# A change to a kernel

A Trainium2 kernel in Tile for eight cores. Each change is traced through the code before it is run; then its result is given, and at the end why.

## The inputs

From the reference program:

~~~python
kernel_name = 'mk_flamingo_gated_d1_seqx_r4_0ad9af'
~~~

The reference program's inputs, by name, type and shape, before any split over the cores:

~~~text
x: bfloat16 [64, 128, 256]
ctx_1024: bfloat16 [64, 128, 256]
g_xattn: bfloat16 [1]
g_ffn: bfloat16 [1]
L0_xattn_Wq: bfloat16 [256, 256]
L0_xattn_bq: bfloat16 [256]
L0_xattn_Wk: bfloat16 [256, 256]
L0_xattn_bk: bfloat16 [256]
L0_xattn_Wv: bfloat16 [256, 256]
L0_xattn_bv: bfloat16 [256]
L0_xattn_Wo: bfloat16 [256, 256]
L0_xattn_bo: bfloat16 [256]
L0_ffn_router_w1: bfloat16 [256, 128]
L0_ffn_router_w2: bfloat16 [128, 16]
L0_ffn_w1: bfloat16 [16, 256, 512]
L0_ffn_w2: bfloat16 [16, 256, 512]
L0_ffn_w3: bfloat16 [16, 512, 256]
~~~

## The kernel

This version passes the check below.

~~~python
import numpy as np
import concourse.bass as bass
from concourse import mybir
from concourse.libnrt import PhysicalAddress, get_dma_mask_from_physical, logical_to_physical_core_id
BF = mybir.dt.bfloat16
FP16 = mybir.dt.float16
F32 = mybir.dt.float32
ACTF = mybir.ActivationFunctionType
OP = mybir.AluOpType
ET = mybir.EngineType
NB = 8
HB = 4
NE = 16
G = 2
GT = G * 128
CAP = 64
NEG = -3.0e38
def input_shard_spec():
    ax = ("core_a", "core_b", "hbm")
    return {"x": (ax, None, None), "ctx_1024": (ax, None, None)}
def _consts():
    t = np.arange(128, dtype=np.float64)
    inv = 1.0 / 10000.0 ** (np.arange(0, 16, 2) / 16.0)
    r = np.arange(128)
    rr = r % 32
    i = rr % 16
    ang = t[None, :] * inv[i % 8][:, None]
    tab = np.where((rr < 16)[:, None], np.cos(ang), np.sin(ang))
    same = (r[:, None] // 32) == (r[None, :] // 32)
    m = same & ((r[:, None] % 16) == (r[None, :] % 16))
    e = np.eye(128, dtype=np.float32)
    f = np.concatenate([tab, tab * 0.25, m], axis=1).astype(np.float32)
    h = np.concatenate([np.broadcast_to(np.arange(128), (128, 128)), np.broadcast_to(np.arange(1, 65), (128, 64)), r[:, None]], axis=1).astype(np.float32)
    return e, f, h
LAT = {"PE": 210, "ACT": 190, "DVE": 130, "POOL": 110}
class Plan:
    def __init__(self, banks=8, fill=None):
        self.steps, self.index, self.banks, self.fill = [], {}, banks, fill
    def add(self, name, eng, dur, fn, deps=(), acq=0, rel=(), tail=0):
        self.index[name] = len(self.steps)
        self.steps.append(dict(name=name, eng=eng, dur=dur, fn=fn, deps=tuple(deps), acq=acq, rel=tuple(rel), tail=tail))
    def order(self):
        n = len(self.steps)
        steps = self.steps
        succ = [[] for _ in range(n)]
        for i, st in enumerate(steps):
            st["di"] = [self.index[d] for d in st["deps"]]
            for d in st["di"]:
                succ[d].append(i)
        bl = [0.0] * n
        for i in reversed(range(n)):
            st = steps[i]
            bl[i] = st["dur"] + max([st["tail"]] + [bl[k] + LAT[st["eng"]] for k in succ[i]])
        holders = {}
        for i, st in enumerate(steps):
            for r in st["rel"]:
                holders.setdefault(self.index[r], set()).add(i)
        done, start, engt = [None] * n, [None] * n, {}
        self.fills = []
        free, releases, t = self.banks, [], 0.0
        pending = set(range(n))
        while pending:
            free += sum(c for rt, c in releases if rt <= t)
            releases = [r for r in releases if r[0] > t]
            for i in sorted((i for i in pending if all(done[d] is not None for d in steps[i]["di"])), key=lambda i: -bl[i]):
                st = steps[i]
                if engt.get(st["eng"], 0.0) > t or free < st["acq"]:
                    continue
                if any(done[d] + (LAT[steps[d]["eng"]] if (steps[d]["eng"] != st["eng"] or st["eng"] == "DVE") else 0) > t for d in st["di"]):
                    continue
                free -= st["acq"]
                start[i], done[i] = t, t + st["dur"]
                engt[st["eng"]] = done[i]
                pending.discard(i)
                for h, hs in holders.items():
                    if i in hs and all(done[k] is not None for k in hs):
                        releases.append((max(done[k] for k in hs) + 150, steps[h]["acq"]))
            if self.fill and engt.get("PE", 0.0) <= t:
                self.fills.append(t)
                engt["PE"] = t + 140
            t += 10.0
            assert t < 1e6
        return sorted(range(n), key=lambda i: (start[i], i)), start, done
    def emit(self):
        idx, start, _ = self.order()
        todo = [(start[i], self.steps[i]["fn"]) for i in idx] + [(t, self.fill) for t in self.fills]
        for _, fn in sorted(todo, key=lambda x: x[0]):
            fn()
def kernel(tc, ins, outs):
    nc = tc.nc
    out = outs[0]
    ec, fc, hc = _consts()
    ec_d = nc.inline_tensor(ec, name="econst")
    fc_d = nc.inline_tensor(fc, name="fconst")
    hc_d = nc.inline_tensor(hc, name="hconst")
    with (
        tc.sbuf_pool(name="const", bufs=1) as cp,
        tc.sbuf_pool(name="wts", bufs=1) as wp,
        tc.sbuf_pool(name="io", bufs=1) as iop,
        tc.sbuf_pool(name="work", bufs=2) as wk,
    ):
        apc = tc.sbuf_pool(name="attn", bufs=2)
        ap = apc.__enter__()
        ppc = tc.psum_pool(name="psa", bufs=8)
        pp = [ppc.__enter__(), None]
        BUFS = {"S": 3, "pj": 2, "ov": 2, "tk": 1}
        def ps(tag, dt=F32):
            n = 512 if dt == F32 else 1024
            if pp[1] is None:
                return pp[0].tile([128, n], dt, name="psb", tag="psb", bufs=8)
            return pp[1].tile([128, n], dt, name="ps" + tag, tag=tag, bufs=BUFS[tag])
        x_sb = iop.tile([128, NB, 256], BF, name="x_sb")
        c_sb = ap.tile([128, NB, 256], BF, name="c_sb", bufs=1)
        xd, cd = ins["x"], ins["ctx_1024"]
        ect = ap.tile([128, 128], F32, name="ect", bufs=1)
        fct = ap.tile([128, 384], F32, name="fct", bufs=1)
        hct = ap.tile([128, 193], F32, name="hct", bufs=1)
        wn = {nm: ap.tile([128, 2, 256], BF, name=f"wn_{nm}", bufs=1) for nm in "qkvo"}
        rows = ap.tile([1, 4, 256], BF, name="rows", bufs=1)
        gr = cp.tile([1, 2], BF, name="gr")
        def ldx(q, dst, src, b):
            q.dma_start(out=dst[:, b:b + G], in_=src[b:b + G].rearrange("b t d -> t b d"))
        def ldw(q, nm):
            q.dma_start(out=wn[nm][:], in_=ins[f"L0_xattn_W{nm}"][:, :].rearrange("(c p) d -> p c d", p=128))
        def ldr(q, j):
            q.dma_start(out=rows[:, j], in_=ins["L0_xattn_" + ("bq", "bk", "bv", "bo")[j]][:].unsqueeze(0))
        nc.sync.dma_start(out=ect[:], in_=ec_d[:, :])
        ldr(nc.gpsimd, 1)
        ldr(nc.gpsimd, 0)
        ldw(nc.scalar, "k")
        ldx(nc.sync, x_sb, xd, 0)
        ldw(nc.scalar, "q")
        ldx(nc.sync, c_sb, cd, 0)
        nc.scalar.dma_start(out=fct[:], in_=fc_d[:, :])
        ones_r = cp.tile([1, 128], BF, name="ones_r")
        nc.vector.memset(ones_r[:], 1.0)
        nhalf = cp.tile([128, 2], F32, name="nhalf")
        nc.vector.memset(nhalf[:], -0.5)
        wz = cp.tile([128, 256], BF, name="wz")
        nc.vector.memset(wz[:], 0.0)
        wps = ps("S")
        def keep_warm(n=1):
            for _ in range(n):
                nc.tensor.matmul(wps[:, 0:256], lhsT=wz[:, 0:128], rhs=wz[:], start=True, stop=True)
        keep_warm(12)
        warm = cp.tile([1, 1], F32, name="warm")
        nc.scalar.activation(warm[:], nhalf[0:1, 0:1], ACTF.Tanh)
        ldw(nc.sync, "v")
        ldw(nc.sync, "o")
        ldr(nc.gpsimd, 2)
        ldr(nc.gpsimd, 3)
        nc.gpsimd.dma_start(out=gr[:, 0:1], in_=ins["g_xattn"][:].unsqueeze(0))
        nc.gpsimd.dma_start(out=gr[:, 1:2], in_=ins["g_ffn"][:].unsqueeze(0))
        for b0 in (2, 4, 6):
            ldx(nc.sync, x_sb, xd, b0)
        for b0 in (2, 4, 6):
            ldx(nc.sync, c_sb, cd, b0)
        nc.sync.dma_start(out=hct[:], in_=hc_d[:, :])
        rw1 = cp.tile([128, 2, 128], BF, name="rw1")
        nc.sync.dma_start(out=rw1[:], in_=ins["L0_ffn_router_w1"][:, :].rearrange("(c p) d -> p c d", p=128))
        rw2 = cp.tile([128, 16], BF, name="rw2")
        nc.sync.dma_start(out=rw2[:], in_=ins["L0_ffn_router_w2"][:, :])
        w1s, w2s, w3s = [], [], []
        for e in range(NE):
            a = wp.tile([128, 2, 512], BF, name=f"w1_{e}")
            b = wp.tile([128, 2, 512], BF, name=f"w2_{e}")
            c = wp.tile([128, 4, 256], BF, name=f"w3_{e}")
            nc.sync.dma_start(out=a[:], in_=ins["L0_ffn_w1"][e].rearrange("(c p) f -> p c f", p=128))
            nc.sync.dma_start(out=b[:], in_=ins["L0_ffn_w2"][e].rearrange("(c p) f -> p c f", p=128))
            nc.sync.dma_start(out=c[:], in_=ins["L0_ffn_w3"][e].rearrange("(c p) d -> p c d", p=128))
            w1s.append(a); w2s.append(b); w3s.append(c)
        tabk = fct[:, 0:128]
        tabq = fct[:, 128:256]
        pidx_t = cp.tile([128, 1], F32, name="pidx")
        pidx = pidx_t[:]
        ident = cp.tile([128, 128], BF, name="ident")
        identh = cp.tile([128, 128], FP16, name="identh")
        mt = cp.tile([128, 128], BF, name="mt")
        itok = cp.tile([128, 128], BF, name="itok")
        iotc = cp.tile([128, 64], BF, name="iotc")
        nc.vector.tensor_copy(ident[:], ect[:])
        def lnstats(srcs):
            n = len(srcs)
            mv = wk.tile([128, 2, 2], F32, name="bmv", tag="bmv", bufs=6)
            rs = wk.tile([128, 2], F32, name="brs", tag="brs", bufs=6)
            ve = wk.tile([128, 2], F32, name="bve", tag="bve", bufs=6)
            for j, src in enumerate(srcs):
                st = wk.tile([128, 6], F32, name="bst", tag="bst", bufs=8)
                nc.vector.bn_stats(st[:], src)
                nc.vector.bn_aggr(mv[:, j], st[:])
            nc.gpsimd.tensor_scalar(ve[:, 0:n], mv[:, 0:n, 1], 1e-5, None, OP.add)
            nc.gpsimd.tensor_tensor(rs[:, 0:n], ve[:, 0:n], nhalf[:, 0:n], OP.pow)
            return mv, rs
        xn = ap.tile([128, NB, 256], FP16, name="xn", bufs=1)
        def xln(grp):
            mv, rs = lnstats([x_sb[:, G * grp + j] for j in range(G)])
            for j in range(G):
                b = G * grp + j
                nc.vector.tensor_scalar(xn[:, b], x_sb[:, b], mv[:, j, 0:1], rs[:, j:j + 1], OP.subtract, OP.mult)
        def add_xln(pl, g):
            T = {}
            def st():
                T["mv"] = wk.tile([128, 2, 2], F32, name="bmv", tag="bmv", bufs=6)
                sts = []
                for j in range(G):
                    q = wk.tile([128, 6], F32, name="bst", tag="bst", bufs=8)
                    nc.vector.bn_stats(q[:], x_sb[:, G * g + j])
                    sts.append(q)
                for j in range(G):
                    nc.vector.bn_aggr(T["mv"][:, j], sts[j][:])
            def pw():
                T["rs"] = wk.tile([128, 2], F32, name="brs", tag="brs", bufs=6)
                ve = wk.tile([128, 2], F32, name="bve", tag="bve", bufs=6)
                nc.gpsimd.tensor_scalar(ve[:], T["mv"][:, :, 1], 1e-5, None, OP.add)
                nc.gpsimd.tensor_tensor(T["rs"][:], ve[:], nhalf[:], OP.pow)
            def nm():
                for j in range(G):
                    b = G * g + j
                    nc.vector.tensor_scalar(xn[:, b], x_sb[:, b], T["mv"][:, j, 0:1], T["rs"][:, j:j + 1], OP.subtract, OP.mult)
            pl.add(f"XS{g}", "DVE", 820, st)
            pl.add(f"XP{g}", "POOL", 950, pw, [f"XS{g}"])
            pl.add(f"XN{g}", "DVE", 512, nm, [f"XP{g}"])
        xln(0)
        nc.vector.tensor_copy(identh[:], ect[:])
        def wtrans(nm):
            t = ps("S", BF)
            v = t[:, 0:512].rearrange("p (c e) -> p c e", c=2)
            for e2 in range(2):
                for dc in range(2):
                    nc.tensor.transpose(v[:, dc, e2 * 128:(e2 + 1) * 128], wn[nm][:, e2, dc * 128:(dc + 1) * 128], ident[:])
            return v
        waug = {}
        for nm in ("k", "q"):
            v = wtrans(nm).rearrange("p c (h i) -> p (c h) i", i=16)
            wa = cp.tile([128, 2, 512], BF, name=f"waug_{nm}")
            wv = wa[:].rearrange("p c (h i) -> p (c h) i", i=32)
            nc.vector.tensor_copy(wv[:, :, 0:16], v)
            nc.scalar.mul(wv[:, :, 16:24], v[:, :, 8:16], -1.0)
            nc.scalar.copy(wv[:, :, 24:32], v[:, :, 0:8])
            waug[nm] = wa
        nc.vector.tensor_copy(mt[:], fct[:, 256:384])
        raug = ap.tile([1, 2, 512], BF, name="raug", bufs=1)
        for j in (1, 0):
            rv = raug[:, j].rearrange("p (h i) -> p h i", i=32)
            sv = rows[:, j].rearrange("p (h i) -> p h i", i=16)
            nc.vector.tensor_copy(rv[:, :, 0:16], sv)
            nc.vector.tensor_scalar(rv[:, :, 16:24], sv[:, :, 8:16], -1.0, None, OP.mult)
            nc.vector.tensor_copy(rv[:, :, 24:32], sv[:, :, 0:8])
        bps = ps("ov")
        for j in (1, 0):
            for m in range(4):
                nc.tensor.matmul(bps[:, 4 * j + m:4 * j + m + 1], lhsT=raug[:, j, m * 128:(m + 1) * 128], rhs=ones_r[:, 0:1], start=True, stop=True)
        bcol = cp.tile([128, 12], F32, name="bcol")
        nc.vector.tensor_copy(bcol[:, 0:8], bps[:, 0:8])
        wvT = cp.tile([128, 2, 256], BF, name="wvT")
        nc.scalar.copy(wvT[:], wtrans("v"))
        woT = cp.tile([128, 2, 256], BF, name="woT")
        wo_ps = wtrans("o")
        bp2 = ps("ov")
        for c in range(2):
            nc.tensor.matmul(bp2[:, 8 + c:9 + c], lhsT=rows[:, 2, c * 128:(c + 1) * 128], rhs=ones_r[:, 0:1], start=True, stop=True)
        nc.tensor.matmul(bp2[:, 10:12], lhsT=ones_r[:], rhs=gr[:], start=True, stop=True)
        nc.vector.tensor_copy(bcol[:, 8:12], bp2[:, 8:12])
        tg = cp.tile([128, 2], F32, name="tg")
        nc.scalar.activation(tg[:], bcol[:, 10:12], ACTF.Tanh)
        nc.scalar.mul(woT[:], wo_ps, tg[:, 0:1])
        bvc = cp.tile([128, 2], BF, name="bvc")
        nc.vector.tensor_copy(bvc[:], bcol[:, 8:10])
        tgbo = cp.tile([1, 256], BF, name="tgbo")
        def add_consts(pl):
            T = {}
            def bo():
                T["b"] = ps("ov")
                for c in range(2):
                    nc.tensor.matmul(T["b"][0:1, 0:256], lhsT=bvc[:, c:c + 1], rhs=woT[:, c], start=(c == 0), stop=(c == 1))
            def be():
                nc.vector.scalar_tensor_tensor(tgbo[:], rows[:, 3], tg[0:1, 0:1], T["b"][0:1, 0:256], OP.mult, OP.add)
            pl.add("LA", "PE", 280, bo, ["k00"], acq=1)
            pl.add("LB", "DVE", 390, be, ["LA"], rel=["LA"])
            pl.add("LC", "POOL", 1400, later_consts, ["XP3"])
        ones64 = cp.tile([32, 128], F32, name="ones64")
        v_all = ap.tile([128, 4, 16, 17], BF, name="v_all", bufs=1)
        rw2p = cp.tile([128, G, 32], BF, name="rw2p")
        nc.gpsimd.memset(v_all[:, :, :, 16:17], 1.0)
        nc.gpsimd.memset(ones64[:], 1.0)
        nc.gpsimd.memset(rw2p[:], 0.0)
        def later_consts():
            nc.gpsimd.tensor_copy(pidx, hct[:, 192:193])
            nc.gpsimd.tensor_copy(itok[:], hct[:, 0:128])
            nc.gpsimd.tensor_copy(iotc[:], hct[:, 128:192])
            for b in range(G):
                nc.gpsimd.tensor_copy(rw2p[:, b, 16 * b:16 * b + 16], rw2[:])
        x1 = iop.tile([128, NB, 256], F32, name="x1")
        h16 = iop.tile([128, NB, 256], FP16, name="h16")
        zr = iop.tile([128, NB, 16], F32, name="zr")
        B = {}
        def add_proj(pl, g):
            b0 = g * G
            T = {}
            def tr(dt, key, src, idm):
                def f():
                    t = ps("pj", dt)
                    v = t[:, 0:512].rearrange("p (c j t) -> p c j t", c=2, j=G)
                    for j in range(G):
                        for c in range(2):
                            nc.tensor.transpose(v[:, c, j], src[:, b0 + j, c * 128:(c + 1) * 128], idm[:])
                    T[key] = v
                return f
            def ev(key, dt):
                def f():
                    d = ap.tile([128, 2, G, 128], dt, name=key, tag=key)
                    nc.vector.tensor_copy(d[:], T[key])
                    B[key, g] = d
                return f
            prev = g - 2
            pl.add(f"Tc{g}", "PE", 270, tr(BF, "cT", c_sb, ident), acq=1)
            pl.add(f"Tce{g}", "DVE", 331, ev("cT", BF), [f"Tc{g}"] + ([f"V{prev}"] if prev >= 0 else []), rel=[f"Tc{g}"])
            pl.add(f"Tx{g}", "PE", 270, tr(FP16, "xnT", xn, identh), [f"XN{g}"] if g else [], acq=1)
            pl.add(f"Txe{g}", "DVE", 331, ev("xnT", FP16), [f"Tx{g}"] + ([f"q{m}{prev}" for m in range(4)] if prev >= 0 else []), rel=[f"Tx{g}"])
            def bufs():
                if ("qab", g) not in B:
                    B["qab", g] = ap.tile([128, 4, G, 128], BF, name="qab", tag="qab")
                    B["kab", g] = ap.tile([128, 4, G, 128], BF, name="kab", tag="kab")
                    B["kr", g] = ap.tile([128, 4, G, 128], BF, name="kr", tag="kr")
            def mm(nm, key, m):
                def f():
                    t = ps("pj")
                    for c in range(2):
                        nc.tensor.matmul(t[:, 0:GT], lhsT=waug[nm][:, c, m * 128:(m + 1) * 128], rhs=B[key, g][:, c].rearrange("p b t -> p (b t)"), start=(c == 0), stop=(c == 1))
                    T[nm, m] = t
                return f
            def rope(nm, m):
                def f():
                    bufs()
                    tab, bc = (tabk, 4) if nm == "k" else (tabq, 0)
                    nc.vector.scalar_tensor_tensor(B[nm + "ab", g][:, m], T[nm, m][:, 0:GT].rearrange("p (b t) -> p b t", b=G), bcol[:, bc + m:bc + m + 1], tab.unsqueeze(1).broadcast_to([128, G, 128]), OP.add, OP.mult)
                return f
            def ropea(m):
                def f():
                    kb = ap.tile([128, G, 128], F32, name="kb", tag="kb", bufs=2)
                    nc.scalar.activation(kb[:].rearrange("p b t -> p (b t)"), T["k", m][:, 0:GT], ACTF.Identity, bias=bcol[:, 4 + m:5 + m])
                    T["kb", m] = kb
                return f
            def ropep(m):
                def f():
                    bufs()
                    nc.gpsimd.tensor_tensor(B["kab", g][:, m], T["kb", m][:], tabk.unsqueeze(1).broadcast_to([128, G, 128]), OP.mult)
                return f
            pq = [f"S{b}{h}" for b in (2 * prev, 2 * prev + 1) for h in range(2)] if prev >= 0 else []
            for m in range(4):
                pl.add(f"k{m}{g}", "PE", 262, mm("k", "cT", m), [f"Tce{g}"], acq=1)
                if m % 2 == 0 and g > 0:
                    pl.add(f"ka{m}{g}", "ACT", 360, ropea(m), [f"k{m}{g}"] , rel=[f"k{m}{g}"])
                    pl.add(f"ke{m}{g}", "POOL", 690, ropep(m), [f"ka{m}{g}"] + pq)
                else:
                    pl.add(f"ke{m}{g}", "DVE", 400, rope("k", m), [f"k{m}{g}"] + pq, rel=[f"k{m}{g}"])
                pl.add(f"q{m}{g}", "PE", 262, mm("q", "xnT", m), [f"Txe{g}"], acq=1)
                pl.add(f"qe{m}{g}", "DVE", 400, rope("q", m), [f"q{m}{g}"] + pq, rel=[f"q{m}{g}"])
            def krm(h):
                def f():
                    t = ps("pj")
                    nc.tensor.matmul(t[:], lhsT=mt[:], rhs=B["kab", g][:, 2 * h:2 * h + 2].rearrange("p m b t -> p (m b t)"), start=True, stop=True)
                    T["kr", h] = t
                return f
            def kre(h):
                def f():
                    nc.scalar.copy(B["kr", g][:, 2 * h:2 * h + 2].rearrange("p m b t -> p (m b t)"), T["kr", h][:])
                return f
            for h in range(2):
                pl.add(f"R{h}{g}", "PE", 262, krm(h), [f"ke{2 * h}{g}", f"ke{2 * h + 1}{g}"], acq=1)
                pl.add(f"Re{h}{g}", "ACT", 478, kre(h), [f"R{h}{g}"], rel=[f"R{h}{g}"])
            def vm():
                t = ps("pj")
                for j in range(G):
                    for c in range(2):
                        nc.tensor.matmul(t[:, j * 256:(j + 1) * 256], lhsT=B["cT", g][:, c, j], rhs=wvT[:, c], start=(c == 0), stop=(c == 1))
                T["v"] = t
            def ve():
                vb = b0 % 4
                nc.scalar.copy(v_all[:, vb:vb + 2, :, 0:16], T["v"][:].rearrange("p (b h i) -> p b h i", b=G, i=16))
            pl.add(f"V{g}", "PE", 524, vm, [f"Tce{g}"], acq=1)
            pl.add(f"Ve{g}", "ACT", 478, ve, [f"V{g}"] + ([f"AV{2 * prev + j}{k}" for j in range(2) for k in range(4)] if prev >= 0 else []), rel=[f"V{g}"])
        def add_scores(pl, b, safe=False):
            g, j = divmod(b, G)
            T = {}
            def s_mm(h):
                def f():
                    if h == 0:
                        B["pt", b] = ap.tile([128, 4, 4, 128], BF, name="pt", tag="pt")
                    qab, kr = B["qab", g], B["kr", g]
                    for k in (2 * h, 2 * h + 1):
                        T[k] = ps("S")
                    for m in range(4):
                        for k in (2 * h, 2 * h + 1):
                            nc.tensor.matmul(T[k][:, m * 128:(m + 1) * 128], lhsT=kr[32 * k:32 * k + 32, m, j], rhs=qab[32 * k:32 * k + 32, m, j], start=True, stop=True)
                return f
            def ex(k):
                def f():
                    nc.scalar.activation(B["pt", b][:, k].rearrange("p m t -> p (m t)"), T[k][:], ACTF.Exp)
                return f
            def mx(k):
                def f():
                    if k == 0:
                        B["pt", b] = ap.tile([128, 4, 4, 128], BF, name="pt", tag="pt")
                    qab, kr = B["qab", g], B["kr", g]
                    s = ps("S")
                    for m in range(4):
                        nc.tensor.matmul(s[:, m * 128:(m + 1) * 128], lhsT=qab[32 * k:32 * k + 32, m, j], rhs=kr[32 * k:32 * k + 32, m, j], start=True, stop=True)
                    mxt = wk.tile([128, 4], F32, name="smx", tag="smx", bufs=1)
                    nc.vector.tensor_reduce(mxt[:], s[:].rearrange("p (m k) -> p m k", m=4), mybir.AxisListType.X, OP.max)
                    nc.vector.tensor_scalar(mxt[:], mxt[:], -1.0, None, OP.mult)
                    p = ap.tile([128, 4, 128], BF, name="kb", tag="kb", bufs=2)
                    for m in range(4):
                        nc.scalar.activation(p[:, m], s[:, m * 128:(m + 1) * 128], ACTF.Exp, bias=mxt[:, m:m + 1])
                    t = ps("pj", BF)
                    for m in range(4):
                        nc.tensor.transpose(t[:, m * 128:(m + 1) * 128], p[:, m], ident[:])
                    nc.scalar.copy(B["pt", b][:, k].rearrange("p m t -> p (m t)"), t[:, 0:512])
                return f
            def av(k):
                def f():
                    if k == 0:
                        T["a"] = ps("tk")
                    for m in range(4):
                        hh = 4 * m + k
                        nc.tensor.matmul(T["a"][:, hh * 17:hh * 17 + 17], lhsT=B["pt", b][:, k, m], rhs=v_all[:, b % 4, hh], start=True, stop=True)
                return f
            def rc():
                T["v"] = T["a"][:, 0:272].rearrange("p (h i) -> p h i", i=17)
                nc.vector.reciprocal(zr[:, b].unsqueeze(2), T["v"][:, :, 16:17])
            def on():
                if j == 0:
                    B["o", g] = wk.tile([128, G, 256], BF, name="o", tag="o", bufs=3)
                nc.vector.tensor_tensor(B["o", g][:, j].rearrange("p (h i) -> p h i", i=16), T["v"][:, :, 0:16], zr[:, b].unsqueeze(2).broadcast_to([128, 16, 16]), OP.mult)
            src = [f"Re{h}{g}" for h in range(2)] + [f"qe{m}{g}" for m in range(4)]
            for h in range(2):
                if safe:
                    for k in (2 * h, 2 * h + 1):
                        pl.add(f"E{b}{k}", "ACT", 478, mx(k))
                    continue
                pl.add(f"S{b}{h}", "PE", 400, s_mm(h), src, acq=2)
                for k in (2 * h, 2 * h + 1):
                    pl.add(f"E{b}{k}", "ACT", 478, ex(k), [f"S{b}{h}"] + ([f"AV{b - 2}{kk}" for kk in range(4)] if b >= 2 else []), rel=[f"S{b}{h}"], tail=20000)
            for k in range(4):
                pl.add(f"AV{b}{k}", "PE", 110, av(k), [f"E{b}{k}", f"Ve{g}"] + ([f"AV{b}0"] if k else []), acq=1 if k == 0 else 0)
            pl.add(f"Z{b}", "DVE", 165, rc, [f"AV{b}{k}" for k in range(4)])
            pl.add(f"N{b}", "DVE", 335, on, [f"Z{b}"], rel=[f"AV{b}0"])
        TO = {}
        def add_out(pl, g, part):
            b0 = g * G
            T = TO.setdefault(g, {})
            def D(*names):
                return [n for n in names if n in pl.index]
            def ot():
                t = ps("tk", BF)
                T["o"] = t[:, 0:512].rearrange("p (c j t) -> p c j t", c=2, j=G)
                for j in range(G):
                    for c in range(2):
                        nc.tensor.transpose(T["o"][:, c, j], B["o", g][:, j, c * 128:(c + 1) * 128], ident[:])
            def ote():
                T["oT"] = wk.tile([128, 2, G, 128], BF, name="oT", tag="oT", bufs=1)
                nc.vector.tensor_copy(T["oT"][:], T["o"])
            def xm():
                t = T["x"] = ps("tk")
                for j in range(G):
                    tj = t[:, j * 256:(j + 1) * 256]
                    nc.tensor.matmul(tj, lhsT=ident[:], rhs=x_sb[:, b0 + j], start=True, stop=False)
                    nc.tensor.matmul(tj, lhsT=ones_r[:, 0:128], rhs=tgbo[:], start=False, stop=False)
                    for c in range(2):
                        nc.tensor.matmul(tj, lhsT=T["oT"][:, c, j], rhs=woT[:, c], start=False, stop=(c == 1))
            def xe():
                nc.scalar.copy(x1[:, b0:b0 + G].rearrange("p j d -> p (j d)"), T["x"][:])
            def st():
                T["mv"] = wk.tile([128, 2, 2], F32, name="bmv", tag="bmv", bufs=6)
                T["st"] = []
                for j in range(G):
                    q = wk.tile([128, 6], F32, name="bst", tag="bst", bufs=8)
                    nc.vector.bn_stats(q[:], T["x"][:, j * 256:(j + 1) * 256])
                    T["st"].append(q)
            def ag():
                for j in range(G):
                    nc.vector.bn_aggr(T["mv"][:, j], T["st"][j][:])
            def pw():
                T["rs"] = wk.tile([128, 2], F32, name="brs", tag="brs", bufs=6)
                ve = wk.tile([128, 2], F32, name="bve", tag="bve", bufs=6)
                nc.gpsimd.tensor_scalar(ve[:], T["mv"][:, :, 1], 1e-5, None, OP.add)
                nc.gpsimd.tensor_tensor(T["rs"][:], ve[:], nhalf[:], OP.pow)
            def hn():
                for j in range(G):
                    nc.vector.tensor_scalar(h16[:, b0 + j], x1[:, b0 + j], T["mv"][:, j, 0:1], T["rs"][:, j:j + 1], OP.subtract, OP.mult)
            def ht():
                t = ps("tk", FP16)
                T["h"] = t[:, 0:512].rearrange("p (c j t) -> p c j t", c=2, j=G)
                for j in range(G):
                    for c in range(2):
                        nc.tensor.transpose(T["h"][:, c, j], h16[:, b0 + j, c * 128:(c + 1) * 128], identh[:])
            def hte():
                T["hT"] = wk.tile([128, 2, G, 128], FP16, name="hT", tag="hT", bufs=1)
                nc.vector.tensor_copy(T["hT"][:], T["h"])
            def rt():
                t = T["r"] = ps("tk")
                for c in range(2):
                    nc.tensor.matmul(t[:, 0:GT], lhsT=rw1[:, c], rhs=T["hT"][:, c].rearrange("p b t -> p (b t)"), start=(c == 0), stop=(c == 1))
            def th():
                T["r2"] = wk.tile([128, GT], F32, name="r2", tag="r2", bufs=1)
                nc.scalar.activation(T["r2"][:], T["r"][:, 0:GT], ACTF.Tanh, scale=0.5)
            def r2():
                nc.vector.scalar_tensor_tensor(T["r2"][:], T["r2"][:], 1.0, T["r"][:, 0:GT], OP.add, OP.mult)
            def rh():
                T["rh"] = wk.tile([128, G, 128], BF, name="rh", tag="rh", bufs=1)
                nc.vector.tensor_copy(T["rh"][:].rearrange("p b t -> p (b t)"), T["r2"][:])
            def rl():
                T["rl"] = wk.tile([128, G, 128], BF, name="rl", tag="rl", bufs=1)
                nc.gpsimd.tensor_tensor(T["rl"][:].rearrange("p b t -> p (b t)"), T["r2"][:], T["rh"][:].rearrange("p b t -> p (b t)"), OP.subtract)
            def lp():
                t = T["l"] = ps("tk")
                n = 0
                for rr in ("rh", "rl"):
                    for j in range(G):
                        nc.tensor.matmul(t[0:32, 0:128], lhsT=rw2p[:, j], rhs=T[rr][:, j], start=(n == 0), stop=(n == 3))
                        n += 1
            def lg():
                L = wk.tile([32, 128], F32, name="L", tag="L", bufs=4)
                m8 = wk.tile([32, 8, 8], F32, name="m8", tag="m8", bufs=4)
                sm = wk.tile([32, 8], F32, name="sm", tag="sm", bufs=4)
                ex = wk.tile([32, 128], F32, name="ex", tag="ex", bufs=4)
                nc.vector.tensor_copy(L[:], T["l"][0:32, 0:128])
                B["tk", g] = (L, m8, sm, ex)
            def mx():
                L, m8, sm, ex = B["tk", g]
                nc.vector.max(m8[:, 0], L[:])
                nc.vector.tensor_scalar(sm[:, 0:1], m8[:, 0, 0:1], -0.25, None, OP.mult)
            def exf():
                L, m8, sm, ex = B["tk", g]
                nc.scalar.activation(ex[:], L[:], ACTF.Tanh, bias=sm[:, 0:1], scale=0.25)
            def exd():
                L, m8, sm, ex = B["tk", g]
                T["d"] = wk.tile([32, 128], F32, name="exd", tag="exd", bufs=2)
                nc.gpsimd.tensor_scalar(T["d"][:], ex[:], -1.0, 1.0, OP.mult, OP.add)
            def exq():
                L, m8, sm, ex = B["tk", g]
                nc.vector.reciprocal(T["d"][:], T["d"][:])
                nc.vector.scalar_tensor_tensor(ex[:], ex[:], 1.0, T["d"][:], OP.add, OP.mult, accum_out=sm[:, 1:2])
            if "O" in part:
                pl.add(f"OT{g}", "PE", 270, ot, D(f"N{b0}", f"N{b0 + 1}"), acq=1)
                pl.add(f"OTe{g}", "DVE", 331, ote, [f"OT{g}"] + D(f"X{g - 1}"), rel=[f"OT{g}"])
                pl.add(f"X{g}", "PE", 1050, xm, [f"OTe{g}"] + D("LB"), acq=1)
                pl.add(f"Xe{g}", "ACT", 478, xe, [f"X{g}"], rel=[f"X{g}"])
                pl.add(f"ST{g}", "DVE", 662, st, [f"X{g}"], rel=[f"X{g}"])
            if "H" not in part:
                return
            pl.add(f"AG{g}", "DVE", 150, ag, D(f"ST{g}"))
            pl.add(f"PW{g}", "POOL", 950, pw, [f"AG{g}"])
            pl.add(f"HN{g}", "DVE", 646, hn, D(f"PW{g}", f"Xe{g}"))
            pl.add(f"HT{g}", "PE", 270, ht, [f"HN{g}"], acq=1)
            pl.add(f"HTe{g}", "DVE", 331, hte, [f"HT{g}"] + D(f"RT{g - 1}"), rel=[f"HT{g}"])
            pl.add(f"RT{g}", "PE", 262, rt, [f"HTe{g}"] + D("LC"), acq=1)
            pl.add(f"TH{g}", "ACT", 264, th, [f"RT{g}"] + D(f"RL{g - 1}"))
            pl.add(f"R2{g}", "DVE", 335, r2, [f"TH{g}"], rel=[f"RT{g}"])
            pl.add(f"RH{g}", "DVE", 202, rh, [f"R2{g}"] + D(f"LP{g - 1}"))
            pl.add(f"RL{g}", "POOL", 623, rl, [f"RH{g}"])
            pl.add(f"LP{g}", "PE", 300, lp, [f"RL{g}"], acq=1)
            pl.add(f"LG{g}", "DVE", 198, lg, [f"LP{g}"], rel=[f"LP{g}"])
            pl.add(f"MX{g}", "DVE", 400, mx, [f"LG{g}"])
            pl.add(f"EA{g}", "ACT", 300, exf, [f"MX{g}"])
            pl.add(f"EB{g}", "POOL", 450, exd, [f"EA{g}"])
            pl.add(f"EX{g}", "DVE", 530, exq, [f"EB{g}"])
        XTs, iws = {}, {}
        def add_topk(pl, q, tag):
            b0 = G * q
            T = {}
            def rnd(r):
                def f():
                    L, m8, sm, ex = B["tk", q]
                    cur = T.get("cur", L)
                    if r:
                        nc.vector.max(m8[:, r], cur[:])
                    nx = wk.tile([32, 128], F32, name="tkw", tag="tkw")
                    nc.vector.match_replace(nx[:], m8[:, r], cur[:], NEG)
                    T["cur"] = nx
                return f
            def mk():
                L, m8, sm, ex = B["tk", q]
                T["mask"] = wk.tile([32, 128], F32, name="mask", tag="mask", bufs=1)
                nc.vector.tensor_tensor(T["mask"][:], T["cur"][:], L[:], OP.not_equal)
                T["cum"] = wk.tile([32, 128], F32, name="cum", tag="cum", bufs=1)
                nc.vector.tensor_tensor_scan(T["cum"][:], ones64[:], T["mask"][:], 0.0, OP.mult, OP.add)
                T["pw"] = wk.tile([32, 2, 128], BF, name="pw", tag="pw", bufs=1)
                nc.vector.tensor_tensor(T["pw"][:, 0], T["cum"][:], T["mask"][:], OP.mult)
            def wt():
                L, m8, sm, ex = B["tk", q]
                me = wk.tile([32, 128], F32, name="me", tag="me", bufs=1)
                nc.vector.scalar_tensor_tensor(me[:], ex[:], 1.0, T["mask"][:], OP.mult, OP.mult, accum_out=sm[:, 2:3])
                nc.vector.scalar_tensor_tensor(sm[:, 3:4], sm[:, 1:2], 1e-9, sm[:, 2:3], OP.mult, OP.add)
                nc.vector.reciprocal(sm[:, 4:5], sm[:, 3:4])
                nc.vector.tensor_scalar(T["pw"][:, 1], me[:], sm[:, 4:5], tg[0:32, 1:2], OP.mult, OP.mult)
            def tr(k):
                def f():
                    T["tp", k] = ps(tag, BF)
                    nc.tensor.transpose(T["tp", k][:, 0:32], T["pw"][:, k], ident[0:32, 0:32])
                return f
            def pte():
                T["pT"] = wk.tile([128, NE, G], BF, name="pT", tag="pT", bufs=1)
                nc.vector.tensor_copy(T["pT"][:], T["tp", 0][:, 0:32].rearrange("p (b e) -> p e b", b=G))
                T["sel"] = wk.tile([128, NE, G, CAP], BF, name="sel", tag="sel", bufs=1)
            def rwe():
                T["RW"] = wk.tile([128, NE, 4], BF, name="RW", tag="RW", bufs=1)
                nc.vector.tensor_copy(T["RW"][:, :, 0], pidx.broadcast_to([128, NE]))
                nc.vector.tensor_copy(T["RW"][:, :, 1:3], T["tp", 1][:, 0:32].rearrange("p (b e) -> p e b", b=G))
            def selm(e0):
                def f():
                    nc.vector.tensor_tensor(T["sel"][:, e0:e0 + 4], iotc[:].unsqueeze(1).unsqueeze(1).broadcast_to([128, 4, G, CAP]), T["pT"][:, e0:e0 + 4].unsqueeze(3).broadcast_to([128, 4, G, CAP]), OP.is_equal)
                return f
            def gm(e0, c):
                def f():
                    t = T["g"] = ps(tag)
                    tv = t[:].rearrange("p (e b c) -> p e b c", e=4, b=G)
                    for j in range(G):
                        nc.tensor.matmul(tv[:, :, j], lhsT=h16[:, b0 + j, c * 128:(c + 1) * 128], rhs=T["sel"][:, e0:e0 + 4, j], start=True, stop=True)
                    T["g", e0, c] = tv
                return f
            def ge(e0, c):
                def f():
                    if "XT" not in T:
                        T["XT"] = XTs[q] = wk.tile([128, NE, 2, G, CAP], FP16, name="XT", tag="XT", bufs=2) if (q not in XTs) else XTs[q]
                    nc.scalar.copy(T["XT"][:, e0:e0 + 4, c], T["g", e0, c])
                return f
            def ipm():
                ip = ps(tag)
                T["ip"] = ip[:, 0:64].rearrange("p (j k) -> p j k", k=4)
                for e in range(NE):
                    nc.tensor.matmul(T["ip"][:, e, 0:3], lhsT=T["sel"][:, e].rearrange("p b c -> p (b c)"), rhs=T["RW"][:, e, 0:3], start=True, stop=True)
            def ipe():
                if q not in iws:
                    iws[q] = wk.tile([128, 2, NE], F32, name="iw", tag="iw", bufs=2)
                iw = iws[q]
                nc.vector.tensor_copy(iw[:, 0], T["ip"][:, :, 0])
                nc.vector.tensor_copy(iw[0:64, 1], T["ip"][0:64, :, 1])
                nc.vector.tensor_copy(iw[64:128, 1], T["ip"][64:128, :, 2])
            first = [f"MX{q}"] if f"MX{q}" in pl.index else []
            for r in range(8):
                pl.add(f"t{r}{q}", "DVE", 330 if r == 0 else 660, rnd(r), [f"t{r - 1}{q}"] if r else first)
            pl.add(f"mk{q}", "DVE", 900, mk, [f"t7{q}"])
            pl.add(f"tp0{q}", "PE", 60, tr(0), [f"mk{q}"], acq=1)
            pl.add(f"pT{q}", "DVE", 131, pte, [f"tp0{q}"], rel=[f"tp0{q}"])
            for e0 in range(0, NE, 4):
                pl.add(f"sel{e0}{q}", "DVE", 602, selm(e0), [f"pT{q}"])
                for c in range(2):
                    pl.add(f"g{e0}_{c}{q}", "PE", 262, gm(e0, c), [f"sel{e0}{q}"] + ([f"HN{q}"] if first else []), acq=1)
                    pl.add(f"ge{e0}_{c}{q}", "ACT", 478, ge(e0, c), [f"g{e0}_{c}{q}"], rel=[f"g{e0}_{c}{q}"], tail=20000)
            pl.add(f"wt{q}", "DVE", 800, wt, [f"mk{q}"] + ([f"EX{q}"] if first else []))
            pl.add(f"tp1{q}", "PE", 60, tr(1), [f"wt{q}"], acq=1)
            pl.add(f"RW{q}", "DVE", 180, rwe, [f"tp1{q}"], rel=[f"tp1{q}"])
            pl.add(f"ip{q}", "PE", 450, ipm, [f"RW{q}", f"sel12{q}"], acq=1)
            pl.add(f"iw{q}", "DVE", 300, ipe, [f"ip{q}"], rel=[f"ip{q}"], tail=18000)
        def side(q):
            pl = Plan()
            if q == 1:
                add_out(pl, 1, "H")
            add_topk(pl, q, "tk")
            if q == 1:
                for g in (2, 3):
                    add_out(pl, g, "OH")
            return pl.steps
        def selt(iw, selT, es):
            for e in es:
                nc.vector.tensor_scalar(selT[:, e], itok[:], iw[:, 0, e:e + 1], iw[:, 1, e:e + 1], OP.is_equal, OP.mult)
        def ffn(q, side):
            XT, iw = XTs[q], iws[q]
            selT = fpool.tile([128, NE, 128], BF, name="selT", tag="selT", bufs=2)
            acc = [ps("ov"), ps("ov")]
            eos = {}
            def combine(es):
                for e in es:
                    for b2 in range(2):
                        nc.tensor.matmul(acc[b2][:, 0:256], lhsT=selT[64 * b2:64 * b2 + 64, e], rhs=eos[e][64 * b2:64 * b2 + 64], start=(e == 0), stop=(e == NE - 1))
            def down(e, a):
                t = ps("pj")
                for f in range(4):
                    nc.tensor.matmul(t[:, 0:256], lhsT=a[:, f], rhs=w3s[e][:, f], start=(f == 0), stop=(f == 3))
                eo = fpool.tile([128, 256], BF, name="eo", tag="eo", bufs=8)
                nc.scalar.copy(eo[:], t[:, 0:256])
                eos[e] = eo
            pend = []
            for e in range(NE):
                g = ps("S"); v = ps("pj")
                for (d, w) in ((g, w1s[e]), (v, w2s[e])):
                    for f in range(4):
                        for k in range(2):
                            nc.tensor.matmul(d[:, f * 128:(f + 1) * 128], lhsT=w[:, k, f * 128:(f + 1) * 128], rhs=XT[:, e, k].rearrange("p b c -> p (b c)"), start=(k == 0), stop=(k == 1))
                sg = fpool.tile([128, 512], F32, name="sg", tag="sg", bufs=3)
                nc.scalar.activation(sg[:], g[:], ACTF.Silu)
                a = fpool.tile([128, 4, 128], BF, name="a", tag="a", bufs=4)
                nc.vector.tensor_tensor(a[:].rearrange("p f n -> p (f n)"), sg[:], v[:], OP.mult)
                pend.append((e, a))
                if len(pend) > 2:
                    down(*pend.pop(0))
                if e < 8:
                    selt(iw, selT, (2 * e, 2 * e + 1))
                if e in (7, 11):
                    combine(range(e - 7, e - 3))
                n = (len(side) + 13) // 14
                for st in side[n * e:n * e + n]:
                    st["fn"]()
            for st in side[n * NE:]:
                st["fn"]()
            combine(range(8, 12))
            while pend:
                down(*pend.pop(0))
            combine(range(12, 16))
            o = o_sb[:, q]
            for b2 in range(2):
                nc.vector.tensor_tensor(o[:, b2], acc[b2][:, 0:256], x1[:, 2 * q + b2], OP.add)
        def arms():
            for arm in tc.SwitchCoreId([ET.Pool], n=256):
                node = int(arm) // 128
                lg = arm.logical
                rank = lg % 8
                lg0 = (lg - rank) % 128
                phys = [logical_to_physical_core_id(lg0 + r, node, trn_type="TRN2") for r in range(8)]
                masks = [get_dma_mask_from_physical(phys[r], phys[0]) for r in range(8)]
                yield rank, PhysicalAddress.from_phys(phys[0], node_id=node), masks
        def send(q, cc):
            o = o_sb[:, q]
            nc.sync.dma_start(out=out[2 * q:2 * q + 2].rearrange("b t d -> t b d"), in_=o)
            for rank, pa, masks in arms():
                if rank == 0:
                    cc.wait_entry_barrier(synchronizes=[land[q]])
                    if q == 3:
                        tot = sum(bin(masks[r]).count("1") for r in range(1, 8))
                        for h in range(4):
                            cc.wait_inc(cc.sems[h], tot, acquire=[land[h]])
                            for r in range(1, 8):
                                lb = 8 * r + h * 2
                                nc.gpsimd.dma_start(out[lb:lb + 2], land[h, r - 1])
                else:
                    cc.remote_dma(land[q, rank - 1].rearrange("b t d -> t b d"), o, remote_sem=cc.sems[q], pid=pa.pnc, routing_id=pa.rid, dma_engine_mask=masks[rank])
        pl = Plan(banks=8)
        for g in range(1, 4):
            add_xln(pl, g)
        for g in range(4):
            add_proj(pl, g)
            if g == 0:
                add_consts(pl)
            for b in (2 * g, 2 * g + 1):
                add_scores(pl, b)
            if g < 2:
                add_out(pl, g, "OH" if g == 0 else "O")
            if g == 0:
                add_topk(pl, 0, "pj")
        with tc.manual_schedule(engines={ET.PE, ET.Activation, ET.DVE, ET.Pool}):
            pl.emit()
        ppc.__exit__(None, None, None)
        apc.__exit__(None, None, None)
        with tc.sbuf_pool(name="ffn", bufs=1, reuse_waits="tile") as fpool, tc.psum_pool(name="psf", bufs=2, reuse_waits="tile") as ppf:
            pp[1] = ppf
            land = nc.dram_tensor("land", [4, 7, 2, 128, 256], BF)
            o_sb = fpool.tile([128, 4, 2, 256], BF, name="o_sb")
            ffn(0, side(1))
            with tc.collective(replica_groups=[list(range(8))], shared_outs=[land[:, :, :, :, :]], sems=4) as cc:
                send(0, cc)
                ffn(1, side(2))
                send(1, cc)
                ffn(2, side(3))
                send(2, cc)
                ffn(3, [])
                send(3, cc)
~~~

## The check

Each version is built for the chip and then run in the instruction-level simulator with its race detector on. The run must end, and the outputs must be finite and agree with the reference within bounds. A version can fail by a data race, a semaphore race, a deadlock, NaN or inf, wrong values, a read of memory that it has not written, or a refusal by the build. The simulator fills memory that was never written with NaN and refuses most reads of bytes that still belong to an earlier tile. Tile gives a tile its slot at its first write; tiles of one tag take their slots in the order in which the code first writes them, while other ready work may be reordered; a deadlock over slots is found when the kernel is built. The race detector takes semaphore waits and drains, with what follows from them, as order. Queue order serves between TensorE's matmuls and transposes, except in the row-tile case below; on another engine it does not order a compute instruction's write after an earlier compute instruction's read, whatever the distance. It also counts as data races, when nothing orders them, two engines on one PSUM bank and 32-partition quadrant, reads included; two matmuls from different row tiles of one tiling mode into one bank and quadrant; and two Pool instructions in which different Q7 cores both read or both write the same 16 partitions, the cores being counted from each operand's start partition. A wait on an engine's compute instruction covers its earlier compute instructions. Most reads of SBUF or PSUM bytes last written under another tensor's name are refused, padding included.

## Change 1, to the kernel above

~~~diff
--- before.py
+++ after.py
@@ -14,6 +14,7 @@
 G = 2
 GT = G * 128
 CAP = 64
+SAFE = 1e20
 NEG = -3.0e38
 def input_shard_spec():
     ax = ("core_a", "core_b", "hbm")
@@ -134,6 +135,9 @@
         nc.scalar.dma_start(out=fct[:], in_=fc_d[:, :])
         ones_r = cp.tile([1, 128], BF, name="ones_r")
         nc.vector.memset(ones_r[:], 1.0)
+        ones_c = cp.tile([128, 1], BF, name="ones_c")
+        nc.vector.memset(ones_c[:], 1.0)
+        flag = cp.tile([1, 1], mybir.dt.int32, name="flag")
         nhalf = cp.tile([128, 2], F32, name="nhalf")
         nc.vector.memset(nhalf[:], -0.5)
         wz = cp.tile([128, 256], BF, name="wz")
@@ -429,7 +433,9 @@
                 T["v"] = T["a"][:, 0:272].rearrange("p (h i) -> p h i", i=17)
                 nc.vector.reciprocal(zr[:, b].unsqueeze(2), T["v"][:, :, 16:17])
             def on():
-                if j == 0:
+                if j == 0 and safe and g == 0:
+                    B["o", g] = ap.tile([128, G, 256], BF, name="og", tag="og", bufs=1)
+                elif j == 0 and not safe:
                     B["o", g] = wk.tile([128, G, 256], BF, name="o", tag="o", bufs=3)
                 nc.vector.tensor_tensor(B["o", g][:, j].rearrange("p (h i) -> p h i", i=16), T["v"][:, :, 0:16], zr[:, b].unsqueeze(2).broadcast_to([128, 16, 16]), OP.mult)
             src = [f"Re{h}{g}" for h in range(2)] + [f"qe{m}{g}" for m in range(4)]
@@ -471,13 +477,12 @@
             def xe():
                 nc.scalar.copy(x1[:, b0:b0 + G].rearrange("p j d -> p (j d)"), T["x"][:])
             def st():
+                if "st" not in T:
+                    T["st"] = [wk.tile([128, 6], F32, name="bst", tag="bst", bufs=8) for _ in range(G)]
+                for j in range(G):
+                    nc.vector.bn_stats(T["st"][j][:], T["x"][:, j * 256:(j + 1) * 256])
+            def ag():
                 T["mv"] = wk.tile([128, 2, 2], F32, name="bmv", tag="bmv", bufs=6)
-                T["st"] = []
-                for j in range(G):
-                    q = wk.tile([128, 6], F32, name="bst", tag="bst", bufs=8)
-                    nc.vector.bn_stats(q[:], T["x"][:, j * 256:(j + 1) * 256])
-                    T["st"].append(q)
-            def ag():
                 for j in range(G):
                     nc.vector.bn_aggr(T["mv"][:, j], T["st"][j][:])
             def pw():
@@ -653,6 +658,38 @@
             pl.add(f"RW{q}", "DVE", 180, rwe, [f"tp1{q}"], rel=[f"tp1{q}"])
             pl.add(f"ip{q}", "PE", 450, ipm, [f"RW{q}", f"sel12{q}"], acq=1)
             pl.add(f"iw{q}", "DVE", 300, ipe, [f"ip{q}"], rel=[f"ip{q}"], tail=18000)
+        def add_flag(pl):
+            T = {}
+            for nm in ("mn", "mx", "gd"):
+                T[nm] = wk.tile([128, 1], BF if nm == "gd" else F32, name="f" + nm, bufs=1)
+            zf = zr[:].rearrange("p b h -> p (b h)")
+            def f1():
+                nc.vector.tensor_reduce(T["mn"][:], zf, mybir.AxisListType.X, OP.min)
+                nc.vector.tensor_reduce(T["mx"][:], zf, mybir.AxisListType.X, OP.max)
+                nc.vector.tensor_scalar(T["mn"][:], T["mn"][:], 1e-20, None, OP.is_ge)
+                nc.vector.scalar_tensor_tensor(T["gd"][:], T["mx"][:], SAFE, T["mn"][:], OP.is_le, OP.mult)
+            def f2():
+                T["p"] = ps("tk")
+                nc.tensor.matmul(T["p"][0:1, 0:1], lhsT=T["gd"][:], rhs=ones_c[:], start=True, stop=True)
+            def f3():
+                nc.vector.tensor_copy(flag[:], T["p"][0:1, 0:1])
+            pl.add("F1", "DVE", 800, f1, [f"Z{b}" for b in range(NB)])
+            pl.add("F2", "PE", 60, f2, ["F1"], acq=1)
+            pl.add("F3", "DVE", 100, f3, ["F2"], rel=["F2"], tail=9000)
+        def redo():
+            pl = Plan()
+            TO.pop(0)
+            for g in range(4):
+                B.pop(("qab", g))
+                add_proj(pl, g)
+                for b in (2 * g, 2 * g + 1):
+                    add_scores(pl, b, safe=True)
+                if g < 2:
+                    add_out(pl, g, "OH" if g == 0 else "O")
+                if g == 0:
+                    add_topk(pl, 0, "pj")
+            for st in pl.steps:
+                st["fn"]()
         def side(q):
             pl = Plan()
             if q == 1:
@@ -748,8 +785,12 @@
                 add_out(pl, g, "OH" if g == 0 else "O")
             if g == 0:
                 add_topk(pl, 0, "pj")
+        add_flag(pl)
         with tc.manual_schedule(engines={ET.PE, ET.Activation, ET.DVE, ET.Pool}):
             pl.emit()
+        good = nc.values_load(flag[:], min_val=0, max_val=128)
+        with tc.If(good < 128):
+            redo()
         ppc.__exit__(None, None, None)
         apc.__exit__(None, None, None)
         with tc.sbuf_pool(name="ffn", bufs=1, reuse_waits="tile") as fpool, tc.psum_pool(name="psf", bufs=2, reuse_waits="tile") as ppf:
~~~

### Trace

**Step 1, the hunks.**
- `SAFE = 1e20`: a constant.
- `ones_c` [128,1] BF and `flag` [1,1] int32 in `cp`; `ones_c` gets a memset.
- `on()`: with `safe` and g = 0 it takes a new `og` tile in `ap`; with `safe` and g > 0 it takes no new tile.
- `st()`/`ag()`: the `bst` tiles are reused if `T` holds them; `bmv` is taken in `ag`.
- `add_flag`: tiles `fmn`, `fmx`, `fgd`; steps F1 (DVE), F2 (PE, one PSUM slot), F3 (DVE).
- `redo()`: replays projection, safe scores, output 0/1 and topk 0 in order.
- Call site: `add_flag(pl)`, `values_load`, `tc.If(good < 128): redo()`.

**Step 2, the flag value.** F1 reads `zr[:]`, [128, 8·16] fp32. Every row b = 0..7 is written by `rc`, and F1 lists `Z0`..`Z7`. The reciprocals of softmax sums for float32-drawn inputs should lie far inside 1e-20..1e20. Then `mn` becomes 1.0 and `gd` = (mx <= SAFE)·1 = 1.0, exact in BF. F2 is `lhsT=gd` [128,1] with `rhs=ones_c` [128,1], both BF, K = 128, M = 1, N = 1: 128.0. F3 casts it to int32 128, within `max_val=128`. `good < 128` is false, so the branch is not taken.

**Step 3, operand legality.** F1 is SBUF only and reduces along the free axis, which VectorE can do. F3 has one PSUM input and an SBUF output. No new Pool instruction touches PSUM. F2 writes with `start=True` and only element [0,0] is read, so nothing unwritten is consumed. `F2` has `acq=1` and F3 releases it.

**Step 4, SBUF space.** Does the extra fit? The attention phase is the peak, with small tiles padded to 32 bytes per partition.
- wts: 16 × 6144 = 98304.
- io: 4096 + 8192 + 4096 + 512 = 16896.
- const: waug 4096, wvT and woT 2048, wz, rw1, tgbo and ones64 2048, ones_r, ident, identh, mt and itok 1280, iotc and rw2p 256, bcol 64, nine small ones 288 (`ones_c` and `flag` included): 10080.
- work: bmv, brs, bve 576; bst 256; o 3072; oT, hT, r2 3072; rh, rl 1024; L 2048; m8 1024; sm 128; ex 2048; exd, tkw 2048; mask, cum, pw, me 2048; pT 64; sel 4096; RW 128; XT 16384; iw 256; smx 32; flag tiles 96: 38400.
- attn: c_sb 4096, ect 512, fct 1536, hct 800, wn 4096, rows 2048, xn 4096, raug 2048, v_all 2176, cT and xnT 4096, qab, kab and kr 12288, kb 2048, pt 8192, og 1024: 49056.

The total is 212736. The Trainium skill gives 224 KiB less 16 KiB of descriptor scratch, 212992. It fits, narrowly. The `kb` tag in `mx` is [128,4,128] BF = 1024, the same as the fp32 [128,2,128], so that slot does not grow. The margin is narrow, but the sum closes on the fitting side.

**Step 5, `og` and the `o` slots.** `o` has 3 slots for g = 0..3; o3 takes o0's slot after OT0. At `redo`, o1, o2 and o3 still own slots, while o0 does not. Writing B["o",0] there would hit a dead tile; `B["o", g] = ap.tile(... name="og" ...)` avoids it. For g = 1..3 `on` writes the live tiles. o2 and o3 are read only in `side(1)`, after the branch. They were written before it, so the untaken path also leaves them valid.

**Step 6, state crossing the branch.** `side(1)` calls `add_out(pl, 1, "H")`, whose `ag` reads `TO[1]["st"]`. Main wrote these through `st` at ST1. In `redo`, only `TO.pop(0)` is done, so g = 1 finds "st" and rewrites the same tiles. Could `mv` be a branch-only tile? No: it is taken in `ag`, which for g = 1 runs after the branch. `XTs[0]` and `iws[0]` are kept by `if (q not in XTs) else XTs[q]` and `if q not in iws`. `x1`, `h16` and `zr` are whole-kernel tiles. `B["tk",0]` is replaced but later work uses q ≥ 1.

**Step 7, names in the replay.** `B.pop(("qab", g))` forces `bufs()` to take new qab, kab, kr at each g; cT and xnT are retaken in `ev`. `xn`, `x_sb`, `c_sb`, `tgbo`, `v_all`'s ones column and `rw2p` persist from main. Dependency names such as `XN1` are missing from this Plan, yet `pl.add` only stores them; `order()` is never called. `D(...)` filters by `pl.index`.

**Step 8, slot order in the replay.** First trip g = 0: Tc, Tce, Tx, Txe, then each k/ke and q/qe pair, R/Re, V/Ve: every PSUM tile is consumed right after it is made. `mx(k)` holds `s` and `t` only; with `a` open at most a few of 8 are live. Middle trip g = 1: `ropea` then `ropep` use one `kb` at a time of 2, and V fills v_all rows 2,3. Last trip g = 3: V overwrites rows 2,3 after the AVs of b = 2,3, earlier in code order. `smx` and `oT` with one buffer are read before the next write. No cycle appears.

**Step 9, bst and main's order.** bst: 2 + 6 tiles, then ST0 and ST1 reuse slots freed by their `bn_aggr`; ST1's pair stays live, leaving 6 for the replay's two. F3's `tail=9000` lifts the Z steps' priority. Could N6 be emitted before OT0 and starve on `o`? OT0 leads to topk 0 with `tail=20000`, so it stays ahead by far.

**Step 10, safe-score layout and banks.** Each `s` takes four matmuls from one row tile 32k into its own bank; `t` is a separate tile. The result is P[q,key], transposed to [key,q], as `av` expects. This path builds even though it does not run.

**Step 11, control.** `flag` is written by F3 before `values_load`, and Tile tracks that read. The details of `values_load` on a [1,1] operand are not printed. No DMA or collective lies inside the branch.

**Step 12, weighing.** No certain fault was found. The riskiest items are the SBUF total, closed at 212736 of about 208 KiB, and the branch-crossing `st` tiles, closed by `if "st" not in T` with `mv` moved to `ag`. The forecast is a pass, with a build refusal as the main residual.

Verdict before the run: it passes the check (chance of passing: 75 in 100).

### Result

The version passed the check.

## Why change 1 passed

A near version deadlocked:

~~~text
concourse.bass_interp.DeadlockException: Deadlock detected!
Tile kab_633 (needed by I-635, InstTensorTensor from kernel.py::351) is waiting for a slot of tag 'kab' (without tag= or offset=, a tile's tag is its name) of pool 'attn' (bufs=2); all of that tag's slots are held by kab_430, kab_591.
Tile kb_703 (needed by I-704, InstActivation from kernel.py::345) is waiting for a slot of tag 'kb' (without tag= or offset=, a tile's tag is its name) of pool 'attn' (bufs=2); all of that tag's slots are held by kb_616, kb_625.
[cut]
~~~

From that version to this one:

~~~diff
--- before.py
+++ after.py
@@ -681,4 +681,5 @@
             TO.pop(0)
             for g in range(4):
+                B.pop(("qab", g))
                 add_proj(pl, g)
                 for b in (2 * g, 2 * g + 1):
~~~

The easiest place to break was the replay of projection inside `redo()`. `bufs()` takes new `qab`, `kab` and `kr` tiles only `if ("qab", g) not in B`, and the main plan has already filled those keys. `B.pop(("qab", g))` removes the one tested key, so all three tiles are taken anew and the main tiles end with their main-plan readers.

The near version differs by that line alone. There `ropep` and `rope` in the replay write the main plan's tiles, so each tile's release waits for code after `pl.emit()`. With `bufs=2` for four groups, the third group's tile cannot get a slot until the replay, and the replay follows it.

The message fits: `kab_633`, written by an InstTensorTensor, waits while `kab_430` and `kab_591` hold both slots. These are likely groups 2, 0 and 1. The wait on `kb_703` is likely a consequence, since `kb` tiles are freed by the stuck `ropep`. The rule that a release depends on all accessors comes from Tile; the held slots come from the message.

On a chip. No chip run of this version is shown, and a pass in the simulator leaves that open.

The trace in hindsight. Step 7 quotes the deciding line and its effect on `bufs()`, but never says what reuse would cause, and step 12 ranks other places as riskiest. Step 5 is false in "would hit a dead tile": a replay write to `B["o",0]` would keep that tile alive, so with three `o` slots for four groups the fourth would wait for a slot, the near version's fault again (not run). The space sum recounts to 212736 of about 212,800 bytes, and the build's acceptance settles that doubt and the `values_load` operand in step 11. Building also settles the slot order of step 8. The values of the replay path remain untested if, as step 2 argues, the branch was not taken.

To carry over. When a change replays code that caches tiles in a dictionary, check for each cached tile that the replay takes a new one, or that its tag has enough slots to keep the old one alive until the replay.
